# A change to a kernel

A Trainium2 kernel in raw Bass. Each change is traced through the code before it is run; then its result is given, and at the end why.

## The kernel

This version passes the check below. Parts that the changes do not touch are left out, as marked.

~~~python
from contextlib import ExitStack
import concourse.bass as bass
from concourse import mybir
F32 = mybir.dt.float32
F32R = mybir.dt.float32r
ALU = mybir.AluOpType
ACT = mybir.ActivationFunctionType
AX_X = mybir.AxisListType.X
P = 128
B, T, D = 4, 512, 320
L = 2
J, C = 1601, 192
H, DH = 20, 16
F = 4 * D
EPS = 1e-5
HG = 4
G = H // HG
TT = T // P
KC = 3
DC = [(c * P, min(P, D - c * P)) for c in range(KC)]
CC = C // 2
JP = J + 1
JT = (J + P - 1) // P
JN = [(n, min(512, JP - n)) for n in range(0, JP, 512)]
FM = F // P
RING = 3
DRING = 4
QK_RING = 3
class Attn:
    def __init__(self, keys, key_rows, units, unit_at, stage, slot0, kt0, num0):
        self.keys = keys
        self.kt = len(key_rows)
        self.key_rows = key_rows
        self.units = units
        self.unit_at = unit_at
        self.mt_at = self.kt - 1
        self.stage = stage
        self.slots = 4 * self.kt + 2
        self.slot0, self.kt0, self.num0 = slot0, kt0, num0
    def turn_slot(self, g):
        if isinstance(g, int):
            return self.slot0 + (0 if g == 0 else g * self.slots - 1)
        return g * self.slots + (self.slot0 - 1)
    def bank_at(self, g):
        return g * (4 + 2 * len(self.units)) + (POS[self.stage] + 2 * len(self.units))
def spread(n, kt, first, last):
    at = [0] * kt
    for i in range(n):
        at[first + i * (last - first + 1) // n] += 1
    return at
HALF = 802
SELF_UNITS = [(h, (q, q + 1), 0, T) for h in range(HG) for q in range(0, TT, 2)]
CROSS_UNITS = [(h, (q,), n, min(HALF, JP - n)) for h in range(HG) for q in range(TT) for n in (0, HALF)]
SELF = Attn(T, [P] * TT, SELF_UNITS, spread(len(SELF_UNITS), TT, 1, 3), "max1", 0, 0, 0)
CROSS = Attn(JP, [min(P, J - k * P) for k in range(JT)], CROSS_UNITS, spread(len(CROSS_UNITS), JT, 2, 11),
             "max2", G * SELF.slots, G * SELF.kt, G)
SLOTS = G * (SELF.slots + CROSS.slots)
KTS = G * (SELF.kt + CROSS.kt)
GROUPS = 2 * G
KT_CREDIT = 2 + TT
assert SELF.slots % RING == 0 and CROSS.slots % RING == 0 and SELF.kt0 % 2 == 0 and CROSS.kt0 % 2 == 0
STAGES = [("t1", KC, 1, 0), ("q1", KC, 1, 0), ("k1", KC, 1, 0), ("v1", TT, 1, 3),
# ... lines 63 to 66 left out
POS, COUNT, WIDTH, SKIP = {}, {}, {}, {}
BANKS = 0
for _name, _n, _w, _skip in STAGES:
    POS[_name], COUNT[_name], WIDTH[_name], SKIP[_name] = BANKS, _n, _w, _skip
    BANKS += _n * _w + _skip
assert BANKS % DRING == 0 and all(POS[s] % DRING == 0 for s in ("max1", "max2", "ff1"))
def done(stage, i=None):
    return POS[stage] + (COUNT[stage] if i is None else i + 1) * WIDTH[stage]
def begin(stage, i):
    return POS[stage] + (i + 1) * WIDTH[stage]
def step(stage, i):
    return WIDTH[stage] + (SKIP[stage] if i == COUNT[stage] - 1 else 0)
KEY_JOBS = [(c, n, cols) for n, cols in JN for c in range(KC)]
ROW_JOBS = [(c, 0, T) for c in range(KC)]
QK0 = {"q1": 0, "k1": KC, "q2": 2 * KC, "k2": 3 * KC}
QK_TILES = 3 * KC + len(KEY_JOBS)
assert QK_TILES % QK_RING == 0
STACK = {"q": (0, 1, 0), "k": (0, 0, 1)}
K_ROWS = 3 * DH
Q_ROWS = 64
STAGE_DMAS = 4
STORE_DMAS = 3
SMALL = ["q1", "k1", "v1", "q2"]
def blocks_kernel(nc, x, ctx_in, w, out):
    es = ExitStack()
    with es:
        def sb(name, shape, dt=F32):
            return es.enter_context(nc.sbuf_tensor(name, shape, dt))
        def sem(name):
            return es.enter_context(nc.semaphore(name))
# ... lines 97 to 101 left out
        brow = sb("brow", [P, 3, D])
        gcol = sb("gcol", [P, 3, 2, KC])
        b1col = sb("b1col", [P, 2, FM])
        X = sb("X", [P, TT, D])
        HN = sb("HN", [P, TT, D])
        hT = sb("hT", [P, KC, T])
        stats = sb("stats", [P, TT, 6])
        mv = sb("mv", [P, TT, 2])
        rstd = sb("rstd", [P, 2, TT])
        CT = sb("CT", [P, JT, C])
        cT_OA = sb("cT_OA", [P, 2 * JP])
        cT = cT_OA[0:CC, :].rearrange("p (c n) -> p c n", c=2)
        OA = cT_OA[:, 0:(G + 1) * T].rearrange("p (g n) -> p g n", g=G + 1)
        V_uT = sb("V_uT", [P, FM * T])
        V = V_uT[:, 0:JT * D].rearrange("p (k n) -> p k n", k=JT)
        uT = V_uT[:, :].rearrange("p (m n) -> p m n", m=FM)
        KS = sb("KS", [P, 2, 2, JP], F32R)
        QS = sb("QS", [P, 2, HG, T], F32R)
        VS = sb("VS", [P, 2, JT, HG, 32])
        ET = sb("ET", [P, 2, HG, T])
        QK = ET[:, :, :, :].rearrange("p a h n -> p (a h) n")
        OU = sb("OU", [P, T])
        RD = sb("RD", [P, TT, HG])
        mx = sb("mx", [P, TT, HG, 2])
        nm = sb("nm", [P, TT, HG])
        MS = sb("MS", [P, TT, 2, 2, 2])
        MT = sb("MT", [2 * HG, T])
# ... lines 129 to 131 left out
        pd = [es.enter_context(nc.psum_tensor(f"pd{i}", [P, 2, 512], F32)) for i in range(DRING // 2)]
        pr = [es.enter_context(nc.psum_tensor(f"pr{i}", [P, 512], F32)) for i in range(RING)]
        po = es.enter_context(nc.psum_tensor("po", [P, 512], F32))
        def bank(pos):
            return pd[(pos % DRING) // 2][:, pos % 2, :]
        def split_tile(q, part, rows, cols):
            return QK[0:rows, 2 * (q % QK_RING) + part, 0:cols]
        scr = {k: nc.dram_tensor("scr_" + k, (H, Q_ROWS if k[0] == "q" else K_ROWS, JP if k == "k2" else T), F32,
# ... lines 140 to 145 left out
        x_in = sem("x_in")
        ctx_loaded = sem("ctx_loaded")
        wff1_in = [sem(f"wff1_in{i}") for i in range(2)]
        bank_ready = sem("bank_ready")
        bank_free = sem("bank_free")
        slot_ready = sem("slot_ready")
        slot_free = sem("slot_free")
        high_ready = sem("high_ready")
        stored = [sem(f"stored{i}") for i in range(QK_RING)]
        stats_done = sem("stats_done")
# ... lines 156 to 159 left out
        bias_done = sem("bias_done")
        staged = sem("staged")
        vals_staged = sem("vals_staged")
        keys_done = sem("keys_done")
# ... lines 164 to 167 left out
        x_stored = sem("x_stored")
        passed = sem("passed")
        block = es.enter_context(nc.Block())
        def alone(eng):
            eng.sem_inc(passed, 1)
        def pairs(eng, group):
            with eng.Fori(0, G // 2) as i:
                group(i * 2, 0)
                group(i * 2 + 1, 1)
            group(G - 1, 0)
        W_LOADS = 4 * KC + 2 * HG + 2 + 3 + 6 * KC + 2
# ... lines 179 to 181 left out
        CONSTS = 6
        @block.sync
        def _(sp):
            sp.dma_start(out.rearrange("b (s p) d -> (b s) (p d)", p=32),
                         x.rearrange("b (s p) d -> (b s) (p d)", p=32)).then_inc(x_copied, 16)
            for s in stored:
                sp.sem_inc(s, 16 * STORE_DMAS)
            sp.sem_inc(max_in, 32)
            sp.wait_ge(x_copied, 16)
            sp.wait_ge(consts, CONSTS)
            ones = CT[0:2, :, :].rearrange("p t c -> p (t c)")[:, 0:JP]
            for par in range(2):
                for pair in range(2):
                    for e in (0, 64):
                        sp.dma_start(KS[e + 3 * DH:e + 3 * DH + 2, par, pair, :].bitcast(F32), ones
                                     ).then_inc(ones_in, 16)
            sp.wait_ge(zeroed, len(cleared))
            for k in ("q1", "q2"):
                for h in (0, H // 2):
                    sp.dma_start(scr[k][h:h + H // 2, K_ROWS:Q_ROWS, :].rearrange("h r n -> r h n"),
                                 V_uT[0:Q_ROWS - K_ROWS, :].rearrange("p (h n) -> p h n", h=H // 2)
                                 ).then_inc(ones_in, 16)
            sp.wait_ge(ones_in, 16 * 12)
            with sp.Fori(0, L) as l:
                def load(dst, src):
                    sp.dma_start(dst, src).then_inc(w_in, 16)
                def layer(name):
                    a = w[name]
                    return a[bass.ds(l, 1)].rearrange(
                        "l " + " ".join("abc"[:len(a.shape) - 1]) + " -> (l a) " + " ".join("bc"[:len(a.shape) - 2]))
# ... lines 212 to 229 left out
                with sp.Fori(0, B) as b:
                    it = l * B + b
                    entry = out[bass.ds(b, 1)].rearrange("b (t p) d -> p (b t) d", p=P)
                    sp.dma_start(X[:, :, :], entry).then_inc(x_in, 16)
                    full = (JT - 1) * P
                    sp.dma_start(CT[:, 0:JT - 1, :], ctx_in[bass.ds(b, 1), 0:full, :].rearrange(
                        "b (t p) c -> p (b t) c", p=P)).then_inc(ctx_loaded, 16)
                    sp.dma_start(CT[0:J - full, JT - 1, :], ctx_in[bass.ds(b, 1), full:J, :].rearrange(
                        "b p c -> (b p) c")).then_inc(ctx_loaded, 16)
                    def store(kind, jobs):
                        for i, (c, n0, cols) in enumerate(jobs):
                            q, (r, m) = QK0[kind] + i, DC[c]
                            sp.wait_ge(bank_free, it * BANKS + DRING + done(kind, i))
                            for k, part in enumerate(STACK[kind[0]]):
                                sp.dma_start(scr[kind][r // DH:(r + m) // DH, k * DH:(k + 1) * DH, n0:n0 + cols],
                                             split_tile(q, part, m, cols)).then_inc(stored[q % QK_RING], 16)
                    def wait_stored(tiles):
                        for s in range(QK_RING):
                            n = (tiles - s + QK_RING - 1) // QK_RING
                            sp.wait_ge(stored[s], it * (16 * STORE_DMAS * QK_TILES // QK_RING) + 16 * STORE_DMAS * (1 + n))
                            alone(sp)
                    def attention(a, qs, ks):
                        def group(g, par):
                            sp.wait_ge(keys_done, it * KTS + g * a.kt + (KT_CREDIT + a.kt0 - a.kt))
                            for e in range(2):
                                sp.dma_start(KS[64 * e:64 * e + K_ROWS, par, :, 0:a.keys].bitcast(F32),
                                             ks[bass.ds(g * HG + e, HG // 2, 2), :, :].rearrange("h r n -> r h n")
                                             ).then_inc(staged, 16)
                                sp.dma_start(QS[64 * e:64 * e + Q_ROWS, par, e::2, :].bitcast(F32),
                                             qs[bass.ds(g * HG + e, HG // 2, 2), :, :].rearrange("h r n -> r h n")
                                             ).then_inc(staged, 16)
                            sp.wait_ge(slot_free, it * SLOTS + RING + 1 + a.turn_slot(g))
                            for e in range(2):
                                r = 64 * e + K_ROWS
                                sp.dma_start(QS[r:r + 2, par, e::2, :].bitcast(F32), MT[4 * e:4 * e + 4, :]
                                             ).then_inc(max_in, 16)
                        group(0, 0)
                        with sp.Fori(0, G // 2) as i:
                            group(i * 2 + 1, 1)
                            group(i * 2 + 2, 0)
# ... lines 270 to 273 left out
                    store("q2", ROW_JOBS)
                    store("k2", KEY_JOBS)
                    wait_stored(QK_TILES)
                    attention(CROSS, scr["q2"], scr["k2"])
                    with sp.Fori(0, FM // 2) as i:
                        for a in range(2):
                            m = i * 2 + a
                            sp.wait_ge(bank_ready, it * BANKS + m * 2 + (POS["ff1"] - 2))
                            for v in range(2):
                                for c, (r, rows) in enumerate(DC):
                                    sp.dma_start(wff1[0:rows, a, c, v, :],
                                                 w["ff_w1"][bass.ds(l, 1), r:r + rows, bass.ds(m * P + v * F, P)
                                                            ].rearrange("l p n -> (l p) n")).then_inc(wff1_in[a], 16)
                    sp.wait_ge(bank_free, it * BANKS + DRING + BANKS)
                    sp.dma_start(entry, X[:, :, :]).then_inc(x_stored, 16)
                    sp.wait_ge(x_stored, it * 16 + 16)
                    alone(sp)
        @block.gpsimd
        def _(pool):
            gp = nc.gpsimd
            for t in cleared:
                gp.memset(t, 0.0).then_inc(zeroed, 1)
            pool.sem_inc(vals_staged, 1)
            gp.memset(minus_half[:, :], -0.5).then_inc(consts, 1)
            gp.memset(OU[:, :], 1.0).then_inc(consts, 1)
            gp.memset(CT[:, :, :], 1.0).then_inc(consts, 1)
            pool.wait_ge(zeroed, len(cleared))
            gp.affine_select(out=ident[:, :], in_=ident[:, :], compare_op=ALU.not_equal, fill=1.0,
                             base=0, pattern=[[-1, P]], channel_multiplier=1).then_inc(consts, 1)
            of_head = sel[:, :].rearrange("p (a m) -> p a m", a=HG)
            gp.affine_select(out=of_head, in_=of_head, compare_op=ALU.not_equal, fill=1.0,
                             base=-DH, pattern=[[-32, HG], [0, 32]], channel_multiplier=1).then_inc(consts, 1)
            gp.memset(VS[:, :, :, :, DH:DH + 1], 1.0).then_inc(consts, 1)
            with pool.Fori(0, L) as l:
                pool.wait_ge(w_in, l * (16 * W_LOADS) + 16 * W_LOADS)
                alone(pool)
                with pool.Fori(0, B) as b:
                    it = l * B + b
                    def norm_scale(i):
                        pool.wait_ge(mean_done, it * (3 * TT) + TT * (i + 1))
                        alone(pool)
                        gp.tensor_scalar(rstd[:, 0, :], mv[:, :, 1], EPS, None, ALU.add).then_inc(var_done, 1)
                        pool.wait_ge(var_done, it * 3 + i + 1)
                        gp.tensor_tensor(rstd[:, 1, :], rstd[:, 0, :], minus_half[:, :], ALU.pow
                                         ).then_inc(rstd_done, 1)
                        pool.wait_ge(norm_done, it * (3 * TT) + TT * (i + 1))
                        for t in range(TT):
                            gp.tensor_tensor(X[:, t, :], X[:, t, :], brow[:, i, :], ALU.add).then_inc(bias_done, 1)
                    def attention(a, stage):
                        def stage_values(g, par):
                            pool.wait_ge(keys_done, it * KTS + g * a.kt + (KT_CREDIT + a.kt0 - a.kt))
                            alone(pool)
                            for k in range(0, a.kt, 4):
                                n = min(4, a.kt - k)
                                ins = gp.tensor_copy(VS[:, par, k:k + n, :, 0:DH],
                                                     V[:, k:k + n, bass.ds(g * (HG * DH), HG * DH)].rearrange(
                                                         "p k (h d) -> p k h d", h=HG))
                            ins.then_inc(vals_staged, 1)
                        pool.wait_ge(bank_free, it * BANKS + DRING + done(stage))
                        alone(pool)
                        pairs(pool, stage_values)
                    norm_scale(0)
                    attention(SELF, "v1")
                    norm_scale(1)
                    attention(CROSS, "v2")
                    norm_scale(2)
        @block.scalar
        def _(act):
            act.sem_inc(slot_free, RING)
            act.sem_inc(sums_out, 1)
            with act.Fori(0, L) as l:
                act.wait_ge(w_in, l * (16 * W_LOADS) + 16 * W_LOADS)
                with act.Fori(0, B) as b:
                    it = l * B + b
                    def high(kind, jobs, scale):
                        for i, (c, n0, cols) in enumerate(jobs):
                            q, m = QK0[kind] + i, DC[c][1]
                            act.wait_ge(bank_ready, it * BANKS + done(kind, i))
                            act.wait_ge(stored[q % QK_RING], it * (16 * STORE_DMAS * QK_TILES // QK_RING) + 16 * STORE_DMAS * (1 + q // QK_RING))
                            nc.scalar.activation(split_tile(q, 0, m, cols).bitcast(F32R),
                                                 bank(POS[kind] + i)[0:m, 0:cols], ACT.Copy, scale=scale
                                                 ).then_inc(high_ready, 1)
                    def attention(a):
                        def turn(g, r, slot, skip=0):
                            act.wait_ge(max_in, it * (32 * GROUPS) + g * 32 + 32 * (a.num0 + 1))
                            act.wait_ge(slot_ready, it * SLOTS + slot + 1)
                            nc.scalar.copy(MT[:, :], pr[r % RING][0:2 * HG, :]).then_inc(slot_free, 1 + skip)
                        def group(g, par, last=False):
                            r, slot = 1, g * a.slots + (a.slot0 + 1)
                            for k, m in enumerate(a.key_rows):
                                act.wait_ge(keys_done, it * KTS + g * a.kt + (a.kt0 + k + KT_CREDIT - 1))
                                for h in range(HG):
                                    act.wait_ge(slot_ready, it * SLOTS + slot + 1)
                                    skip = last and k == a.kt - 1 and h == HG - 1
                                    nc.scalar.activation(ET[0:m, (par * a.kt + k) % 2, h, :], pr[r % RING][0:m, :],
                                                         ACT.Exp).then_inc(slot_free, 2 if skip else 1)
                                    r, slot = r + 1, slot + 1
                                if k == a.mt_at and not last:
                                    turn(g + 1, r, slot, skip=1)
                            act.wait_ge(keys_done, it * KTS + g * a.kt + (a.kt0 + a.kt + KT_CREDIT))
                            act.wait_ge(bank_free, it * BANKS + (a.bank_at(g) + 4 + DRING))
                            nc.scalar.copy(OU[:, :], po[:, :]).then_inc(sums_out, 1)
                        turn(0, 0, a.slot0)
                        with act.Fori(0, G // 2) as i:
                            group(i * 2, 0)
                            group(i * 2 + 1, 1)
                        group(G - 1, 0, last=True)
                    high("q1", ROW_JOBS, DH ** -0.5)
                    high("k1", ROW_JOBS, 1.0)
                    attention(SELF)
                    high("q2", ROW_JOBS, DH ** -0.5)
                    high("k2", KEY_JOBS, 1.0)
                    attention(CROSS)
                    with act.Fori(0, FM // 2) as i:
                        for j in range(2):
                            m = i * 2 + j
                            act.wait_ge(bank_ready, it * BANKS + m * 2 + (POS["ff1"] + 1))
                            act.wait_ge(bank_free, it * BANKS + m * 2 + (POS["ff1"] + DRING - 2))
                            nc.scalar.activation(ET[:, 0, j, :], bank(2 * j), ACT.Gelu,
                                                 bias=b1col[:, 1, bass.ds(m, 1)]).then_inc(gate_done, 1)
        @block.vector
        def _(dve):
            v = nc.vector
            dve.sem_inc(bank_free, DRING)
            with dve.Fori(0, L) as l:
                dve.wait_ge(w_in, l * (16 * W_LOADS) + 16 * W_LOADS)
                alone(dve)
                with dve.Fori(0, B) as b:
                    it = l * B + b
                    def normalise(i):
                        for t in range(TT):
                            v.bn_stats(stats[:, t, :], X[:, t, :]).then_inc(stats_done, 1)
                        for t in range(TT):
                            dve.wait_ge(stats_done, it * (3 * TT) + TT * i + t + 1)
                            alone(dve)
                            v.bn_aggr(mv[:, t, :], stats[:, t, :]).then_inc(mean_done, 1)
                        dve.wait_ge(rstd_done, it * 3 + i + 1)
                        for t in range(TT):
                            v.tensor_scalar(HN[:, t, :], X[:, t, :], mv[:, t, 0:1], rstd[:, 1, t:t + 1],
                                            ALU.subtract, ALU.mult).then_inc(norm_done, 1)
                        stage = f"t{i + 1}"
                        for c, (r, m) in enumerate(DC):
                            dve.wait_ge(bank_ready, it * BANKS + done(stage, c))
                            v.tensor_scalar(hT[0:m, c, :], bank(POS[stage] + c)[0:m, :], gcol[0:m, i, 0, c:c + 1],
                                            gcol[0:m, i, 1, c:c + 1], ALU.mult, ALU.add
                                            ).then_inc(bank_free, step(stage, c))
                    def low(kind, jobs, scale):
                        for i, (c, n0, cols) in enumerate(jobs):
                            q, m = QK0[kind] + i, DC[c][1]
                            dve.wait_ge(high_ready, it * QK_TILES + q + 1)
                            v.scalar_tensor_tensor(split_tile(q, 1, m, cols), bank(POS[kind] + i)[0:m, 0:cols],
                                                   scale, split_tile(q, 0, m, cols), ALU.mult, ALU.subtract
                                                   ).then_inc(bank_free, step(kind, i))
                    def take_values(stage, rows, groups):
                        dve.wait_ge(vals_staged, it * GROUPS + groups + 1)
                        for k, m in enumerate(rows):
                            dve.wait_ge(bank_ready, it * BANKS + done(stage, k))
                            v.tensor_copy(V[0:m, k, :], bank(POS[stage] + k)[0:m, 0:D]
                                          ).then_inc(bank_free, step(stage, k))
                    def attention(a):
                        def maxima(g, at):
                            for u, (h, qts, n0, cols) in enumerate(a.units):
                                dve.wait_ge(bank_ready, it * BANKS + at + (2 * u + 2))
                                both = pd[u % 2]
                                if a is SELF:
                                    v.reduce_max(mx[:, qts[0]:qts[0] + 2, h, 0], both[:, :, 0:cols], AX_X
                                                 ).then_inc(bank_free, 2)
                                else:
                                    v.reduce_max(mx[:, qts[0], h, n0 // HALF:n0 // HALF + 1],
                                                 both[:, :, :].rearrange("p a n -> p (a n)")[:, 0:cols], AX_X
                                                 ).then_inc(bank_free, 2)
                            dve.wait_ge(bank_free, it * BANKS + at + (2 * len(a.units) + DRING))
                            by_parity = nm[:, :, :].rearrange("p t (b e) -> p t e b", e=2)
                            v.tensor_reduce(nm[:, :, :], mx[:, :, :, 0:1 if a is SELF else 2], AX_X, ALU.max,
                                            negate=True).then_inc(max_steps, 1)
                            dve.wait_ge(max_steps, it * (3 * GROUPS) + g * 3 + (3 * a.num0 + 1))
                            v.tensor_copy(MS[:, :, :, 0, :].bitcast(F32R), by_parity).then_inc(max_steps, 1)
                            dve.wait_ge(max_steps, it * (3 * GROUPS) + g * 3 + (3 * a.num0 + 2))
                            v.tensor_tensor(MS[:, :, :, 1, :], by_parity, MS[:, :, :, 0, :], ALU.subtract
                                            ).then_inc(max_steps, 1)
                        def divide(g, at):
                            dve.wait_ge(bank_ready, it * BANKS + at + 2)
                            v.reciprocal(RD[:, :, :].rearrange("p t h -> p (t h)"), pd[0][:, 0, 0:TT * HG]
                                         ).then_inc(bank_free, 2)
                            dve.wait_ge(bank_ready, it * BANKS + at + 4)
                            dst = OA[:, G, :] if g is G else OA[:, bass.ds(g, 1), :].rearrange("p g n -> p (g n)")
                            v.tensor_tensor(dst, pd[1][:, 0, :], OU[:, :], ALU.mult).then_inc(bank_free, 2)
                        maxima(0, POS[a.stage])
                        with dve.Fori(0, G - 1) as i:
                            divide(i, a.bank_at(i))
                            maxima(i + 1, a.bank_at(i) + 4)
                        divide(G - 1, a.bank_at(G - 1))
                        divide(G, a.bank_at(G - 1) + 4)
                    def add_to_x(stage, biases):
                        for t in range(TT):
                            dve.wait_ge(bias_done, it * (3 * TT) + TT * biases + t + 1)
                            dve.wait_ge(bank_ready, it * BANKS + done(stage, t))
                            v.tensor_tensor(X[:, t, :], bank(POS[stage] + t)[:, 0:D], X[:, t, :], ALU.add
                                            ).then_inc(bank_free, step(stage, t))
                        dve.wait_ge(bank_free, it * BANKS + DRING + done(stage))
                        alone(dve)
# ... lines 475 to 483 left out
                    for c in range(2):
                        for i, (n0, cols) in enumerate(JN):
                            j = c * len(JN) + i
                            dve.wait_ge(bank_ready, it * BANKS + done("tc", j))
                            if n0 + cols > J:
                                v.tensor_copy(cT[:, c, J:JP], bank(POS["tc"] + j)[0:CC, J - 1 - n0:J - n0])
# ... lines 490 to 497 left out
                    with dve.Fori(0, FM // 2) as i:
                        for j in range(2):
# ... lines 500 to 502 left out
                            v.scalar_tensor_tensor(uT[:, bass.ds(m, 1), :].rearrange("p m n -> p (m n)"),
                                                   bank(2 * j + 1), b1col[:, 0, bass.ds(m, 1)], ET[:, 0, j, :],
                                                   ALU.add, ALU.mult).then_inc(bank_free, 2)
                    add_to_x("ff2", 2)
        @block.tensor
        def _(pe):
            mm = nc.tensor.matmul
            pe.sem_inc(keys_done, KT_CREDIT)
            pe.wait_ge(zeroed, len(cleared))
            pe.wait_ge(consts, CONSTS)
            pe.wait_ge(ones_in, 16 * 12)
            with pe.Fori(0, L) as l:
                pe.wait_ge(w_in, l * (16 * W_LOADS) + 16 * W_LOADS)
                alone(pe)
                with pe.Fori(0, B) as b:
                    it = l * B + b
                    def turn_norm(i):
                        stage = f"t{i + 1}"
                        for c, (r, m) in enumerate(DC):
                            pe.wait_ge(bank_free, it * BANKS + begin(stage, c))
                            alone(pe)
                            for t in range(TT):
                                if c == 0:
                                    pe.wait_ge(norm_done, it * (3 * TT) + TT * i + t + 1)
                                ins = nc.tensor.transpose(bank(POS[stage] + c)[0:m, t * P:(t + 1) * P],
                                                          HN[:, t, r:r + m], ident[:, :])
                            ins.then_inc(bank_ready, step(stage, c))
                    def project(kind):
                        for c, (r, m) in enumerate(DC):
                            pe.wait_ge(bank_free, it * BANKS + begin(kind, c))
                            for k in range(KC):
                                ins = mm(bank(POS[kind] + c)[0:m, :], wsq[kind][:, k, r:r + m], hT[:, k, :],
                                         start=k == 0, stop=k == KC - 1)
                            ins.then_inc(bank_ready, step(kind, c))
                    def attention(a):
                        def unit(par, u, at):
                            h, qts, n0, cols = a.units[u]
                            pe.wait_ge(bank_free, it * BANKS + at + (2 * u + 2))
                            if a is SELF:
                                parts = [(q, j, 0, cols) for j, q in enumerate(qts)]
                            else:
                                parts = [(qts[0], 0, n0, 512), (qts[0], 1, n0 + 512, cols - 512)]
                            for q, j, n, width in parts:
                                ins = mm(pd[u % 2][:, j, 0:width], QS[:, par, h, q * P:(q + 1) * P],
                                         KS[:, par, h // 2, n:n + width], start=True, stop=True)
                            ins.then_inc(bank_ready, 2)
                        def turn_max(g, r, slot, skip=0):
                            pe.wait_ge(slot_free, it * SLOTS + slot + 1)
                            pe.wait_ge(max_steps, it * (3 * GROUPS) + g * 3 + 3 * (a.num0 + 1))
                            for q in range(TT):
                                ins = mm(pr[r % RING][0:2 * HG, q * P:(q + 1) * P],
                                         MS[:, q, :, :, :].rearrange("p e a b -> p (e a b)"), ident[:, :],
                                         start=True, stop=True)
                            ins.then_inc(slot_ready, 1 + skip)
                        def weigh(g, par, k):
                            m = a.key_rows[k]
                            for h in range(HG):
                                n = 4 * (k + 1)
                                if h == 0:
                                    pe.wait_ge(slot_free, it * SLOTS + g * a.slots + (a.slot0 + 1 + n + RING))
                                ins = mm(po[32 * h:32 * h + 32, :], VS[0:m, par, k, h, :],
                                         ET[0:m, (par * a.kt + k) % 2, h, :], start=k == 0, stop=k == a.kt - 1)
                            ins.then_inc(keys_done, 1)
                        def turn_divisors(g, at):
                            pe.wait_ge(sums_out, it * GROUPS + g + (a.num0 + 1))
                            pe.wait_ge(bank_free, it * BANKS + at + 2)
                            for q in range(TT):
                                ins = mm(pd[0][:, 0, q * HG:(q + 1) * HG], OU[:, q * P:(q + 1) * P], sel[:, ::32],
                                         start=True, stop=True)
                            ins.then_inc(bank_ready, 2)
                        def spread_reciprocals(at):
                            pe.wait_ge(bank_free, it * BANKS + at + (DRING + 2))
                            for q in range(TT):
                                for h in range(HG):
                                    ins = mm(pd[1][32 * h:32 * h + 32, 0, q * P:(q + 1) * P],
                                             RD[:, q, h:h + 1].to_broadcast([P, 32]), ident[:, :],
                                             start=True, stop=True)
                            ins.then_inc(bank_ready, 2)
                        def group(g, par, last=False):
                            r, slot, u = 1, g * a.slots + (a.slot0 + 1), 0
                            at = a.bank_at(g)
                            if not last:
                                nxt = g + 1
                            pe.wait_ge(max_in, it * (32 * GROUPS) + g * 32 + 32 * (a.num0 + 2))
                            for k, m in enumerate(a.key_rows):
                                for h in range(HG):
                                    pe.wait_ge(slot_free, it * SLOTS + slot + 1)
                                    skip = last and k == a.kt - 1 and h == HG - 1
                                    mm(pr[r % RING][0:m, :], KS[:, par, h // 2, k * P:k * P + m], QS[:, par, h, :],
                                       start=True, stop=True).then_inc(slot_ready, 2 if skip else 1)
                                    r, slot = r + 1, slot + 1
                                    if k == 0 and h == 2:
                                        turn_divisors(g, at)
                                if k == 1:
                                    spread_reciprocals(at)
                                if not last:
                                    if u == 0 and a.unit_at[k]:
                                        pe.wait_ge(staged, it * (16 * STAGE_DMAS * GROUPS) + nxt * (16 * STAGE_DMAS)
                                                   + 16 * STAGE_DMAS * (a.num0 + 1))
                                    for _ in range(a.unit_at[k]):
                                        unit(1 - par, u, at + 4)
                                        u += 1
                                if k == 1:
                                    pe.wait_ge(vals_staged, it * GROUPS + g + (a.num0 + 2))
                                if k:
                                    weigh(g, par, k - 1)
                                if k == a.mt_at and not last:
                                    turn_max(nxt, r, slot, skip=1)
                            weigh(g, par, a.kt - 1)
                            if last:
                                turn_divisors(G, at + 4)
                                spread_reciprocals(at + 4)
                        pe.wait_ge(staged, it * (16 * STAGE_DMAS * GROUPS) + 16 * STAGE_DMAS * (a.num0 + 1))
                        for u in range(len(a.units)):
                            unit(0, u, POS[a.stage])
# ... lines 618 to 622 left out
                    def project_out(kind):
                        pe.wait_ge(bank_free, it * BANKS + (DRING + POS[kind]))
                        for t in range(TT):
                            pe.wait_ge(bank_free, it * BANKS + begin(kind, t))
                            for g in range(G):
                                ins = mm(bank(POS[kind] + t)[:, 0:D], OA[:, g + 1, t * P:(t + 1) * P], wo[kind][:, g, :],
                                         start=g == 0, stop=g == G - 1)
                            ins.then_inc(bank_ready, step(kind, t))
                    turn_norm(0)
                    pe.wait_ge(bank_free, it * BANKS + (DRING + done("t1")))
                    project("q1")
                    project("k1")
                    for t in range(TT):
                        pe.wait_ge(bank_free, it * BANKS + begin("v1", t))
                        for k in range(KC):
                            ins = mm(bank(POS["v1"] + t)[:, 0:D], hT[:, k, t * P:(t + 1) * P], wsq["v1"][:, k, :],
                                     start=k == 0, stop=k == KC - 1)
                        ins.then_inc(bank_ready, step("v1", t))
                    attention(SELF)
                    project_out("o1")
# ... lines 643 to 691 left out
_W = ["n1_g", "n1_b", "q1", "k1", "v1", "o1_w", "o1_b", "n2_g", "n2_b", "q2", "k2", "v2", "o2_w", "o2_b",
      "n3_g", "n3_b", "ff_w1", "ff_b1", "ff_w2", "ff_b2"]
def kernel(**inputs):
# ... lines 695 to 703 left out
    aps = {name: nc.dram_tensor(name, a.shape, mybir.dt.from_np(a.dtype), kind="ExternalInput").ap()
           for name, a in arrays.items()}
    out = nc.dram_tensor("out_dram", (B, T, D), F32, kind="ExternalOutput").ap()
# ... lines 707 to 709 left out
~~~

## The check

Each version is built for the chip and then run in the instruction-level simulator with its race detector on. The run must end, and the outputs must be finite and agree with the reference within bounds. A version can fail by a data race, a semaphore race, a deadlock, NaN or inf, wrong values, a read of memory that it has not written, or a refusal by the build. The simulator fills memory that was never written with NaN and refuses most reads of bytes that still belong to an earlier tile. The race detector takes semaphore waits and drains, with what follows from them, as order. Queue order serves between TensorE's matmuls and transposes, except in the row-tile case below; on another engine it does not order a compute instruction's write after an earlier compute instruction's read, whatever the distance. It also counts as data races, when nothing orders them, two engines on one PSUM bank and 32-partition quadrant, reads included; two matmuls from different row tiles of one tiling mode into one bank and quadrant; and two Pool instructions in which different Q7 cores both read or both write the same 16 partitions, the cores being counted from each operand's start partition. A wait on an engine's compute instruction covers its earlier compute instructions. Most reads of SBUF or PSUM bytes last written under another tensor's name are refused, padding included.

## Change 1, to the kernel above

~~~diff
--- before.py
+++ after.py
@@ -27,20 +27,20 @@
 DRING = 4
 QK_RING = 3
 class Attn:
-    def __init__(self, keys, key_rows, units, unit_at, stage, slot0, kt0, num0):
+    def __init__(self, keys, key_rows, units, unit_at, mt_at, stage, slot0, kt0, num0):
         self.keys = keys
         self.kt = len(key_rows)
         self.key_rows = key_rows
         self.units = units
         self.unit_at = unit_at
-        self.mt_at = self.kt - 1
+        self.mt_at = mt_at
         self.stage = stage
         self.slots = 4 * self.kt + 2
         self.slot0, self.kt0, self.num0 = slot0, kt0, num0
     def turn_slot(self, g):
-        if isinstance(g, int):
-            return self.slot0 + (0 if g == 0 else g * self.slots - 1)
-        return g * self.slots + (self.slot0 - 1)
+        if isinstance(g, int) and g == 0:
+            return self.slot0
+        return g * self.slots + (self.slot0 + 1 - self.slots + 4 * (self.mt_at + 1))
     def bank_at(self, g):
         return g * (4 + 2 * len(self.units)) + (POS[self.stage] + 2 * len(self.units))
 def spread(n, kt, first, last):
@@ -51,8 +51,8 @@
 HALF = 802
 SELF_UNITS = [(h, (q, q + 1), 0, T) for h in range(HG) for q in range(0, TT, 2)]
 CROSS_UNITS = [(h, (q,), n, min(HALF, JP - n)) for h in range(HG) for q in range(TT) for n in (0, HALF)]
-SELF = Attn(T, [P] * TT, SELF_UNITS, spread(len(SELF_UNITS), TT, 1, 3), "max1", 0, 0, 0)
-CROSS = Attn(JP, [min(P, J - k * P) for k in range(JT)], CROSS_UNITS, spread(len(CROSS_UNITS), JT, 2, 11),
+SELF = Attn(T, [P] * TT, SELF_UNITS, [2, 3, 3, 0], 2, "max1", 0, 0, 0)
+CROSS = Attn(JP, [min(P, J - k * P) for k in range(JT)], CROSS_UNITS, spread(len(CROSS_UNITS), JT, 1, 10), 11,
              "max2", G * SELF.slots, G * SELF.kt, G)
 SLOTS = G * (SELF.slots + CROSS.slots)
 KTS = G * (SELF.kt + CROSS.kt)
@@ -70,6 +70,7 @@
     POS[_name], COUNT[_name], WIDTH[_name], SKIP[_name] = BANKS, _n, _w, _skip
     BANKS += _n * _w + _skip
 assert BANKS % DRING == 0 and all(POS[s] % DRING == 0 for s in ("max1", "max2", "ff1"))
+UNIT_PLACES = {0: (), 1: (3,), 2: (1, 4), 3: (0, 2, 4), 4: (0, 1, 3, 4)}
 def done(stage, i=None):
     return POS[stage] + (COUNT[stage] if i is None else i + 1) * WIDTH[stage]
 def begin(stage, i):
@@ -103,6 +104,7 @@
         gcol = sb("gcol", [P, 3, 2, KC])
         b1col = sb("b1col", [P, 2, FM])
         X = sb("X", [P, TT, D])
+        XN = sb("XN", [P, TT, D])
         HN = sb("HN", [P, TT, D])
         hT = sb("hT", [P, KC, T])
         stats = sb("stats", [P, TT, 6])
@@ -187,6 +189,7 @@
             for s in stored:
                 sp.sem_inc(s, 16 * STORE_DMAS)
             sp.sem_inc(max_in, 32)
+            sp.sem_inc(x_stored, 16)
             sp.wait_ge(x_copied, 16)
             sp.wait_ge(consts, CONSTS)
             ones = CT[0:2, :, :].rearrange("p t c -> p (t c)")[:, 0:JP]
@@ -202,6 +205,15 @@
                                  V_uT[0:Q_ROWS - K_ROWS, :].rearrange("p (h n) -> p h n", h=H // 2)
                                  ).then_inc(ones_in, 16)
             sp.wait_ge(ones_in, 16 * 12)
+            def load_entry(b):
+                full = (JT - 1) * P
+                sp.dma_start(XN[:, :, :], out[bass.ds(b, 1)].rearrange("b (t p) d -> p (b t) d", p=P)
+                             ).then_inc(x_in, 16)
+                sp.dma_start(CT[:, 0:JT - 1, :], ctx_in[bass.ds(b, 1), 0:full, :].rearrange(
+                    "b (t p) c -> p (b t) c", p=P)).then_inc(ctx_loaded, 16)
+                sp.dma_start(CT[0:J - full, JT - 1, :], ctx_in[bass.ds(b, 1), full:J, :].rearrange(
+                    "b p c -> (b p) c")).then_inc(ctx_loaded, 16)
+            load_entry(0)
             with sp.Fori(0, L) as l:
                 def load(dst, src):
                     sp.dma_start(dst, src).then_inc(w_in, 16)
@@ -230,12 +242,6 @@
                 with sp.Fori(0, B) as b:
                     it = l * B + b
                     entry = out[bass.ds(b, 1)].rearrange("b (t p) d -> p (b t) d", p=P)
-                    sp.dma_start(X[:, :, :], entry).then_inc(x_in, 16)
-                    full = (JT - 1) * P
-                    sp.dma_start(CT[:, 0:JT - 1, :], ctx_in[bass.ds(b, 1), 0:full, :].rearrange(
-                        "b (t p) c -> p (b t) c", p=P)).then_inc(ctx_loaded, 16)
-                    sp.dma_start(CT[0:J - full, JT - 1, :], ctx_in[bass.ds(b, 1), full:J, :].rearrange(
-                        "b p c -> (b p) c")).then_inc(ctx_loaded, 16)
                     def store(kind, jobs):
                         for i, (c, n0, cols) in enumerate(jobs):
                             q, (r, m) = QK0[kind] + i, DC[c]
@@ -250,7 +256,8 @@
                             alone(sp)
                     def attention(a, qs, ks):
                         def group(g, par):
-                            sp.wait_ge(keys_done, it * KTS + g * a.kt + (KT_CREDIT + a.kt0 - a.kt))
+                            if not (isinstance(g, int) and g == 0):
+                                sp.wait_ge(slot_ready, it * SLOTS + g * a.slots + (a.slot0 - a.slots + 1))
                             for e in range(2):
                                 sp.dma_start(KS[64 * e:64 * e + K_ROWS, par, :, 0:a.keys].bitcast(F32),
                                              ks[bass.ds(g * HG + e, HG // 2, 2), :, :].rearrange("h r n -> r h n")
@@ -274,6 +281,11 @@
                     store("q2", ROW_JOBS)
                     store("k2", KEY_JOBS)
                     wait_stored(QK_TILES)
+                    sp.wait_ge(bias_done, it * (3 * TT) + TT)
+                    alone(sp)
+                    sp.wait_ge(bank_free, it * BANKS + DRING + done("tc"))
+                    alone(sp)
+                    load_entry((b + 1) % B)
                     attention(CROSS, scr["q2"], scr["k2"])
                     with sp.Fori(0, FM // 2) as i:
                         for a in range(2):
@@ -286,8 +298,10 @@
                                                             ].rearrange("l p n -> (l p) n")).then_inc(wff1_in[a], 16)
                     sp.wait_ge(bank_free, it * BANKS + DRING + BANKS)
                     sp.dma_start(entry, X[:, :, :]).then_inc(x_stored, 16)
-                    sp.wait_ge(x_stored, it * 16 + 16)
+                    sp.wait_ge(x_stored, it * 16 + 32)
                     alone(sp)
+            sp.wait_ge(x_in, 16 * (L * B + 1))
+            sp.wait_ge(ctx_loaded, 32 * (L * B + 1))
         @block.gpsimd
         def _(pool):
             gp = nc.gpsimd
@@ -317,8 +331,11 @@
                         gp.tensor_tensor(rstd[:, 1, :], rstd[:, 0, :], minus_half[:, :], ALU.pow
                                          ).then_inc(rstd_done, 1)
                         pool.wait_ge(norm_done, it * (3 * TT) + TT * (i + 1))
+                        if i == 0:
+                            pool.wait_ge(x_stored, it * 16 + 16)
                         for t in range(TT):
-                            gp.tensor_tensor(X[:, t, :], X[:, t, :], brow[:, i, :], ALU.add).then_inc(bias_done, 1)
+                            gp.tensor_tensor(X[:, t, :], (X if i else XN)[:, t, :], brow[:, i, :], ALU.add
+                                             ).then_inc(bias_done, 1)
                     def attention(a, stage):
                         def stage_values(g, par):
                             pool.wait_ge(keys_done, it * KTS + g * a.kt + (KT_CREDIT + a.kt0 - a.kt))
@@ -354,22 +371,23 @@
                                                  bank(POS[kind] + i)[0:m, 0:cols], ACT.Copy, scale=scale
                                                  ).then_inc(high_ready, 1)
                     def attention(a):
-                        def turn(g, r, slot, skip=0):
+                        def turn(g, r, slot):
                             act.wait_ge(max_in, it * (32 * GROUPS) + g * 32 + 32 * (a.num0 + 1))
-                            act.wait_ge(slot_ready, it * SLOTS + slot + 1)
-                            nc.scalar.copy(MT[:, :], pr[r % RING][0:2 * HG, :]).then_inc(slot_free, 1 + skip)
+                            act.wait_ge(slot_ready, it * SLOTS + slot + 2)
+                            nc.scalar.copy(MT[:, :], pr[r % RING][0:2 * HG, :]).then_inc(slot_free, 1)
                         def group(g, par, last=False):
                             r, slot = 1, g * a.slots + (a.slot0 + 1)
                             for k, m in enumerate(a.key_rows):
                                 act.wait_ge(keys_done, it * KTS + g * a.kt + (a.kt0 + k + KT_CREDIT - 1))
                                 for h in range(HG):
-                                    act.wait_ge(slot_ready, it * SLOTS + slot + 1)
-                                    skip = last and k == a.kt - 1 and h == HG - 1
+                                    act.wait_ge(slot_ready, it * SLOTS + slot + 2)
+                                    skip = k == a.kt - 1 and h == HG - 1
                                     nc.scalar.activation(ET[0:m, (par * a.kt + k) % 2, h, :], pr[r % RING][0:m, :],
                                                          ACT.Exp).then_inc(slot_free, 2 if skip else 1)
                                     r, slot = r + 1, slot + 1
                                 if k == a.mt_at and not last:
-                                    turn(g + 1, r, slot, skip=1)
+                                    turn(g + 1, r, slot)
+                                    r, slot = r + 1, slot + 1
                             act.wait_ge(keys_done, it * KTS + g * a.kt + (a.kt0 + a.kt + KT_CREDIT))
                             act.wait_ge(bank_free, it * BANKS + (a.bank_at(g) + 4 + DRING))
                             nc.scalar.copy(OU[:, :], po[:, :]).then_inc(sums_out, 1)
@@ -401,15 +419,16 @@
                 with dve.Fori(0, B) as b:
                     it = l * B + b
                     def normalise(i):
+                        src = X if i else XN
                         for t in range(TT):
-                            v.bn_stats(stats[:, t, :], X[:, t, :]).then_inc(stats_done, 1)
+                            v.bn_stats(stats[:, t, :], src[:, t, :]).then_inc(stats_done, 1)
                         for t in range(TT):
                             dve.wait_ge(stats_done, it * (3 * TT) + TT * i + t + 1)
                             alone(dve)
                             v.bn_aggr(mv[:, t, :], stats[:, t, :]).then_inc(mean_done, 1)
                         dve.wait_ge(rstd_done, it * 3 + i + 1)
                         for t in range(TT):
-                            v.tensor_scalar(HN[:, t, :], X[:, t, :], mv[:, t, 0:1], rstd[:, 1, t:t + 1],
+                            v.tensor_scalar(HN[:, t, :], src[:, t, :], mv[:, t, 0:1], rstd[:, 1, t:t + 1],
                                             ALU.subtract, ALU.mult).then_inc(norm_done, 1)
                         stage = f"t{i + 1}"
                         for c, (r, m) in enumerate(DC):
@@ -508,6 +527,7 @@
         def _(pe):
             mm = nc.tensor.matmul
             pe.sem_inc(keys_done, KT_CREDIT)
+            pe.sem_inc(slot_ready, 1)
             pe.wait_ge(zeroed, len(cleared))
             pe.wait_ge(consts, CONSTS)
             pe.wait_ge(ones_in, 16 * 12)
@@ -546,18 +566,18 @@
                                 ins = mm(pd[u % 2][:, j, 0:width], QS[:, par, h, q * P:(q + 1) * P],
                                          KS[:, par, h // 2, n:n + width], start=True, stop=True)
                             ins.then_inc(bank_ready, 2)
-                        def turn_max(g, r, slot, skip=0):
+                        def turn_max(g, r, slot):
                             pe.wait_ge(slot_free, it * SLOTS + slot + 1)
                             pe.wait_ge(max_steps, it * (3 * GROUPS) + g * 3 + 3 * (a.num0 + 1))
                             for q in range(TT):
                                 ins = mm(pr[r % RING][0:2 * HG, q * P:(q + 1) * P],
                                          MS[:, q, :, :, :].rearrange("p e a b -> p (e a b)"), ident[:, :],
                                          start=True, stop=True)
-                            ins.then_inc(slot_ready, 1 + skip)
-                        def weigh(g, par, k):
+                            ins.then_inc(slot_ready, 1)
+                        def weigh(g, par, k, last):
                             m = a.key_rows[k]
                             for h in range(HG):
-                                n = 4 * (k + 1)
+                                n = 4 * (k + 1) + (1 if k > a.mt_at and not last else 0)
                                 if h == 0:
                                     pe.wait_ge(slot_free, it * SLOTS + g * a.slots + (a.slot0 + 1 + n + RING))
                                 ins = mm(po[32 * h:32 * h + 32, :], VS[0:m, par, k, h, :],
@@ -581,34 +601,38 @@
                         def group(g, par, last=False):
                             r, slot, u = 1, g * a.slots + (a.slot0 + 1), 0
                             at = a.bank_at(g)
-                            if not last:
-                                nxt = g + 1
+                            nxt = g + 1
+                            def next_unit(k, place, u):
+                                places = (3, 4) if k == 0 else UNIT_PLACES[a.unit_at[k]]
+                                if last or place not in places[:a.unit_at[k]]:
+                                    return u
+                                if u == 0:
+                                    pe.wait_ge(staged, it * (16 * STAGE_DMAS * GROUPS) + nxt * (16 * STAGE_DMAS)
+                                               + 16 * STAGE_DMAS * (a.num0 + 1))
+                                unit(1 - par, u, at + 4)
+                                return u + 1
                             pe.wait_ge(max_in, it * (32 * GROUPS) + g * 32 + 32 * (a.num0 + 2))
                             for k, m in enumerate(a.key_rows):
                                 for h in range(HG):
                                     pe.wait_ge(slot_free, it * SLOTS + slot + 1)
-                                    skip = last and k == a.kt - 1 and h == HG - 1
+                                    skip = k == a.kt - 1 and h == HG - 1
                                     mm(pr[r % RING][0:m, :], KS[:, par, h // 2, k * P:k * P + m], QS[:, par, h, :],
                                        start=True, stop=True).then_inc(slot_ready, 2 if skip else 1)
                                     r, slot = r + 1, slot + 1
                                     if k == 0 and h == 2:
                                         turn_divisors(g, at)
-                                if k == 1:
-                                    spread_reciprocals(at)
-                                if not last:
-                                    if u == 0 and a.unit_at[k]:
-                                        pe.wait_ge(staged, it * (16 * STAGE_DMAS * GROUPS) + nxt * (16 * STAGE_DMAS)
-                                                   + 16 * STAGE_DMAS * (a.num0 + 1))
-                                    for _ in range(a.unit_at[k]):
-                                        unit(1 - par, u, at + 4)
-                                        u += 1
+                                    if k == 0 and h == 3:
+                                        spread_reciprocals(at)
+                                    u = next_unit(k, h, u)
                                 if k == 1:
                                     pe.wait_ge(vals_staged, it * GROUPS + g + (a.num0 + 2))
                                 if k:
-                                    weigh(g, par, k - 1)
+                                    weigh(g, par, k - 1, last)
+                                u = next_unit(k, 4, u)
                                 if k == a.mt_at and not last:
-                                    turn_max(nxt, r, slot, skip=1)
-                            weigh(g, par, a.kt - 1)
+                                    turn_max(nxt, r, slot)
+                                    r, slot = r + 1, slot + 1
+                            weigh(g, par, a.kt - 1, last)
                             if last:
                                 turn_divisors(G, at + 4)
                                 spread_reciprocals(at + 4)
~~~

### Trace

1. Hunks in order.
- `Attn`: `mt_at` becomes a parameter; `turn_slot` is recomputed.
- Constants: SELF units `[2, 3, 3, 0]`, `mt_at` 2; CROSS spread 1..10, `mt_at` 11. `UNIT_PLACES` is added.
- SBUF: `XN`, 4*320*4 = 5120 bytes per partition.
- SP: credit on `x_stored`; `load_entry` into `XN` and `CT`, one iteration ahead; staging waits on `slot_ready` instead of `keys_done`; final waits.
- Pool: bias 0 reads `XN`, writes `X`, and waits `x_stored`.
- ACT: `slot_ready` waits rise by 1; the turn sits mid-group; the skip sits on each group's last exp.
- DVE: norm 0 reads `XN`.
- PE: credit on `slot_ready`; units interleaved; `spread_reciprocals` moved to k=0, h=3; `weigh` count; turn moved.

2. Slot totals. SELF has kt=4, slots=18. Group 0 with base 0: turn(0) at slot 0, scores k=0..2 at 1..12, turn(1) at 13, scores k=3 at 14..17, where 17 adds 2 and covers slot 18. Group 1 starts at 18+1=19. The last group (base 72) has scores 73..88, and 88 adds 2, giving 90 = 5*18. CROSS has slots=54: scores 1..48, turn 49, scores 50..53, 53 adding 2. The last group runs 217..268 and ends at count 270. Both `then_inc(slot_ready, 2 if skip else 1)` and the ACT side use the same `skip`.

3. Ring banks. Is `r % RING` equal to slot mod 3 after a mid-group turn? r=13 at slot 13; both sides do `r, slot = r + 1, slot + 1`. All bases are multiples of 3 and r restarts at 1. PE's wait `slot + 1` with credit 3 means slots up to slot-3 are freed. Slot 19 needs 17 slots freed, slot 21 needs 19, supplied by exp 17's increment of 2. The banks agree.

4. `turn_slot(g)`: for SELF g=1, 18+0+1-18+12 = 13, matching step 2. CROSS g=1: 54+90+1-54+48 = 139 = 90+49. SP waits `RING + 1 + 13` = 17, and the MT copy moves `slot_free` from 16 to 17. The last group G-1=4 gives 54+13=67, the turn in group 3. Correct.

5. ACT `slot_ready` waits: credit 1 plus slot+1 completed is slot+2. For the double increment at 17 the semaphore goes 18 to 20 and the wait is 19. Is the left-out call of `turn_max` for group 0 compatible? The attention tail is left out in part; a call without `skip` fits the new signature.

6. `weigh`. SELF k=2, not last: n=12, freed count 13, met by exp slot 12. k=3: n=17, count 18; before exp 17 the count is 17, after it 19. Last group k=3: n=16, base+17; before the last exp it is base+16. CROSS k=12: n=53, same shape. It never passes early.

7. ET double buffering: exp k waits for `weigh` k-2 via `a.kt0 + k + KT_CREDIT - 1`. PE executes `weigh(k-1)` before the turn at k, so exp mt_at+1 can proceed. MT: turn(g+1) waits `max_in` for all earlier MT loads. Nothing circular.

8. Units. SELF: k=0 places `(3, 4)[:2]` gives 2, k=1 gives 3, k=2 gives 3: 8 in total, all before the turn at k=2, since place 4 comes ahead of it. CROSS: 32 units over ten tiles gives 4,3,3,3,3 twice, keys 3 and 4 both in `UNIT_PLACES`; k=0 has `[:0]`; the last unit falls at k=10, before 11. So `max_steps` for g+1 can be met.

9. PSUM positions. SELF at k=0: `turn_divisors` after h=2, `spread_reciprocals` after h=3, then unit 0. DVE does divide(g), reciprocal at at+2, product at at+4, then maxima at at+4. Unit 0 waits `bank_free` at+4+2, i.e. at+2 freed, the reciprocal's read of `pd[0]`. Unit 1 waits for the product's read of `pd[1]`. Could spreading earlier stall? It needs only the reciprocal, which needs only the divisors. The divisors wait for `sums_out` of group g-1; ACT produces that after the last weigh of g-1, already issued. No cycle.

10. SP staging. For g the wait is completed count >= (g-1)*slots+slot0. For SELF g=2 this is semaphore 19; before score 17 it is 18, after it 20. So group 0's scores have read KS and QS parity 0; units for group 0 are earlier on PE. g=1 requires all slots of the earlier attention: for CROSS count 90, reached exactly. g=0 has no wait: parity 0 was last read by group 4 of the preceding attention. SP has just passed `store(...)` waits on `bank_free` for q1 or q2, whose matmuls come after that attention on PE, and the wait covers earlier PE work. Closed.

11. QS rows 48..49: the MT load must follow units for g and the staged load. `slot_free` at the turn follows `turn_max`, which follows `max_steps`, all units and `staged`. The two `staged` batches never overlap, since SP waits for that turn before the next batch.

12. Prefetch. `load_entry(0)` follows `x_copied` and `ones_in` 192, so the `CT` source of ones is already read. Later loads: `bias_done` it*12+4 covers Pool's `XN` reads, and Pool waited `norm_done`, covering DVE's. `CT`: `bank_free` at `done("tc")` covers the transposes of `CT`. Some PE context lines are left out.

13. DRAM. At l=0, b=3 the load reads `out[0]`, stored at b=0 and waited by `x_stored` >= 32. For b<3, `out[b+1]` was not written this layer. The later store to that entry follows DVE's work, which follows `x_in`. The last prefetch is awaited: 16*9 = 144 and 32*9 = 288 match nine loads.

14. `X` overwrite. Pool at iteration `it` waits `x_stored` it*16+16: at it=0 the credit, at it=1 store 0 landed. SP issued that store after all `bank_free`, so DVE's adds are covered. DVE reads `X` only after `bias_done`.

15. The removed barrier: DVE may start norm 0 of the next entry before the store ends. `HN` and `hT` were read by PE work before ff2's `bank_ready`, which DVE waited on. `stats`, and Pool's input from `mv`, were read before `rstd_done`; DVE's own reads of `mv` are covered by `norm_done`, which PE waited on before the transposes whose `bank_ready` DVE waited on. V over `uT`: ff2 matmuls are finished. ACT's `QK` writes follow q1's `bank_ready`, behind ff2 frees and hence DVE's gate reads. Weight reloads still follow SP's `x_stored` wait, now it*16+32, right with the credit.

16. Space: printed tensors come to about 142 KiB with `XN`; the weights' shapes are left out, but the operands used imply roughly 52 KiB. The Trainium skill's SBUF page puts usable space near 208 KiB, so 5 KiB fits plausibly. Pool's new operands are SBUF fp32, legal. `(b + 1) % B` on a loop value is the one new expression form; the printed lines do not settle it.

17. Weighing: slot, bank and DMA counts agree on first, middle and last trips. The riskiest new access is the early load into `XN` and `CT`, closed by `sp.wait_ge(bias_done, it * (3 * TT) + TT)` and the `done("tc")` wait. A pass is expected, with residual doubt about the modulo and unseen lines.

Verdict before the run: it passes the check (chance of passing: 86 in 100).

### Result

The version passed the check.

## Why change 1 passed

A near version failed with a semaphore race:

~~~text
SemaphoreRace: The program ends on core 0 but no engine of the core is ordered after these semaphore increments. Wait for each on core 0 before the program ends (a plain Pool drain also waits for Pool's own DMAs):
  semaphore $106 ctx_loaded: SP (I-457) (incremented it to 288)
~~~

From that version to this one:

~~~diff
--- before.py
+++ after.py
@@ -283,4 +283,5 @@
                     wait_stored(QK_TILES)
                     sp.wait_ge(bias_done, it * (3 * TT) + TT)
+                    alone(sp)
                     sp.wait_ge(bank_free, it * BANKS + DRING + done("tc"))
                     alone(sp)
@@ -300,4 +301,6 @@
                     sp.wait_ge(x_stored, it * 16 + 32)
                     alone(sp)
+            sp.wait_ge(x_in, 16 * (L * B + 1))
+            sp.wait_ge(ctx_loaded, 32 * (L * B + 1))
         @block.gpsimd
         def _(pool):
~~~

The easiest place to break was the load issued one iteration ahead. `load_entry(0)` plus one `load_entry((b + 1) % B)` in each of L*B = 8 trips makes nine loads, and the ninth has no consumer. `ctx_loaded` gets 32 per load, so it ends at 288, while consumption for eight iterations needs only the first 256.

The near version lacked the closing waits. Its message says that no engine is ordered after the increment of `ctx_loaded` to 288; the rule, that some engine must be ordered after such a DMA's increment before the program ends, comes from that message. Here `sp.wait_ge(ctx_loaded, 32 * (L * B + 1))` waits for exactly 288, and `sp.wait_ge(x_in, 16 * (L * B + 1))` for 144. The message prints only `ctx_loaded`; it does not show that `x_in` needed its wait too. The added `alone(sp)` is not what the message names.

Inside the loop, the `bias_done` wait at it*12+4 keeps the load off `XN` while it is read, and `done("tc")` protects `CT`. `sp.wait_ge(x_stored, it * 16 + 32)` lands the store of entry 0 before the trip with b = 3 reads it back. The moved turn keeps its counts: SELF's turn(1) is slot 13 on PE, ACT and in `turn_slot`, and the doubled increment on each group's last score and exp closes the 18 or 54 slots.

On a chip. No chip run of this version is shown, and a pass in the simulator leaves that open.

The trace in hindsight. The forecast was right. Step 13 decided it: nine loads against eight iterations, with 144 and 288 awaited, the very value in the near version's message. It did not state the end-of-program rule that makes the wait for 288 necessary. Steps 2 to 6 carry the slot counts, and they recount correctly, as do the 4,3,3,3,3 spread in step 8 and the waits in step 10.

Step 5 (the left-out call of `turn_max`), step 10 (the q1 store is not printed), step 12 (PE's context lines) and step 16 (weight shapes, and `(b + 1) % B` on a loop value) rested partly on lines left out or a guess. The pass settles that the build accepts the modulo and that the memory fits.

To carry over. When a load is moved one iteration ahead, count the loads against the iterations: unless some engine of the core is ordered after its increment anyway, the extra last load needs a wait on its full semaphore value before the program ends, besides the waits that protect its buffers in the loop.
